# A change to a kernel

A Trainium2 kernel in raw Bass. Each change is traced through the code before it is run; then its result is given, and at the end why.

## The inputs

The reference program's inputs, by name, type and shape:

~~~text
x: float32 [4096, 128]
adj: float32 [4096, 4096]
L0_gnn_W: float32 [128, 128]
L0_gnn_b: float32 [128]
L1_gnn_gat_W: float32 [3, 128, 128]
L1_gnn_gat_a: float32 [3, 256, 1]
L1_gnn_edge_Wih: float32 [384, 128]
L1_gnn_edge_Whh: float32 [384, 128]
L1_gnn_edge_bih: float32 [384]
L1_gnn_edge_bhh: float32 [384]
L1_gnn_node_Wih: float32 [384, 128]
L1_gnn_node_Whh: float32 [384, 128]
L1_gnn_node_bih: float32 [384]
L1_gnn_node_bhh: float32 [384]
L2_gnn_W: float32 [128, 128]
L2_gnn_bias: float32 [128]
L2_gnn_b: float32 [1]
L3_gnn_evals: float32 [4096]
L3_gnn_t: float32 [1]
~~~

## The kernel

This version passes the check below. Parts that the changes do not touch are left out, as marked.

~~~python
from contextlib import ExitStack, contextmanager
import concourse.bass as bass
from concourse import mybir
ALU = mybir.AluOpType
ACT = mybir.ActivationFunctionType
F32 = mybir.dt.float32
BF16 = mybir.dt.bfloat16
I32 = mybir.dt.int32
AX_X = mybir.AxisListType.X
P = 128
N = 4096
D = 128
NT = N // P
HEADS = 3
RING = 4
LN_EPS = 1e-5
ALPHA = 0.2
BIG = float(2.0**100)
CH = 1024
TPC = CH // P
NCH = N // CH
# ... lines 22 to 29 left out
def wait_from(eng, sem, value):
    if not isinstance(value, int) or value > 0:
        eng.wait_ge(sem, value)
class Chain:
    def __init__(self, eng, sem):
        self.eng, self.sem, self.n = eng, sem, 0
# ... lines 36 to 39 left out
def build(nc, t_in, out, stop=99, force_signed=True):
    with ExitStack() as ctx:
        def sb(name, shape, dt=F32, c=ctx):
            return c.enter_context(nc.sbuf_tensor(name, shape, dt))
        live = []
        def sem(name):
            live.append(nc.alloc_semaphore(name=name))
            return live[-1]
        def next_layer():
            nc.clear_and_free_semaphores(live)
            live.clear()
            nc.all_engine_barrier()
        ps = ctx.enter_context(nc.psum_tensor("banks", [P, 8, 512], F32))
# ... lines 53 to 59 stand in the diff
        rstd = sb("rstd", [P, NT])
        diag = sb("diag", [P, NT])
        evals = sb("evals", [P, NT])
        tval = sb("tval", [P, 1])
        bval = sb("bval", [P, 1])
        x_dram = nc.dram_tensor("x_spill", [P, N], F32).ap()
        edge_dram = nc.dram_tensor("edge_spill", [P, N], F32).ap()
        sup_dram = nc.dram_tensor("support_spill", [P, N], F32).ap()
        e_dram = nc.dram_tensor("e_spill", [2 * HEADS, N], F32).ap()
# ... lines 69 to 71 left out
        def vc(k):
            return col[:, k * NT:(k + 1) * NT]
        def inverse_sqrt(dve, link, v, sq_in, sq_out, to_act, from_act):
            nc.vector.reciprocal(sq_in, v).then_inc(to_act, 1)
# ... lines 76 to 79 left out
            link(nc.vector.tensor_scalar(tmp, tmp, -0.5, 1.5, ALU.mult, ALU.add))
            link(nc.vector.tensor_tensor(v, tmp, sq_out, ALU.mult))
        def norm_dve(dve, link, y, to_act, from_act):
            for t in range(NT):
                last = nc.vector.bn_aggr(moments[:, 2 * t:2 * t + 2], stats[:, 6 * t:6 * t + 6])
            link(last)
            mean = moments[:, :].rearrange("p (t k) -> p k t", k=2)
            link(nc.vector.tensor_scalar(rstd[:, :], mean[:, 1, :], LN_EPS, None, ALU.add))
            inverse_sqrt(dve, link, rstd[:, :], vc(4), vc(5), to_act, from_act)
            for t in range(NT):
                last = nc.vector.tensor_scalar(y[:, t * P:(t + 1) * P], y[:, t * P:(t + 1) * P],
                                               moments[:, 2 * t:2 * t + 1], rstd[:, t:t + 1],
# ... lines 92 to 96 left out
        def pe_transposes(pe, src, s_tr, s_ev):
            for q in range(NT // 4):
                if q >= 2:
                    pe.wait_ge(s_ev, q - 1)
                for k in range(4):
                    t = 4 * q + k
                    last = nc.tensor.transpose(ps[:, q % 2, k * P:(k + 1) * P], src[:, t * P:(t + 1) * P],
                                               ident[:, :])
# ... lines 105 to 113 left out
        with ExitStack() as c01:
            x = sb("x0", [P, N], c=c01)
            g = sb("g", [P, N], c=c01)
            ring = [sb(f"ring0_{i}", [P, N], c=c01) for i in range(RING)]
            rowsum = sb("rowsum", [P, NT], c=c01)
            rinv = sb("rinv", [P, NT], c=c01)
            with ExitStack() as c0:
                w = sb("w0", [P, D], c=c0)
                b = sb("b0", [P, D], c=c0)
                xT = sb("xT0", [P, N], c=c0)
                s_id0, s_id, s_w, s_x = sem("id_memset"), sem("id_ready"), sem("w0_in"), sem("x_in")
# ... lines 125 to 128 left out
                with nc.Block() as block:
                    @block.sync
                    def _(sp):
# ... lines 132 to 137 left out
                        sp.dma_start(x[:, :].rearrange("p (t c) -> p t c", c=P), x_node).then_inc(s_x, 16)
                        def load(t, u, r):
                            wait_from(sp, s_rowused, t - RING + 1)
                            sp.dma_start(ring[u][:, :], adj[bass.ts(t, P), :]).then_inc(s_row[u], 16)
                        tiles(sp, load, RING)
                    @block.gpsimd
                    def _(pool):
# ... lines 145 to 158 stand in the diff
                            if q >= 2:
                                pe.wait_ge(s_xT, q - 1)
                            for k in range(4):
                                t = 4 * q + k
                                last = nc.tensor.transpose(ps[:, q % 2, k * P:(k + 1) * P], x[:, t * P:(t + 1) * P],
                                                           ident[:, :])
# ... lines 165 to 181 left out
                    def _(dve):
                        dve.wait_ge(s_w, 96)
                        for q in range(NT // 4):
                            dve.wait_ge(s_h, q + 1)
                            nc.vector.tensor_tensor(
# ... lines 187 to 189 left out
                                ALU.add).then_inc(s_hev, 1)
                        def row_sum(t, u, r):
                            dve.wait_ge(s_row[u], r * 16 + 16)
                            nc.vector.tensor_reduce(rowsum[:, bass.ds(t, 1)], ring[u][:, :], AX_X,
                                                    ALU.add).then_inc(s_rowused, 1)
                        tiles(dve, row_sum, RING)
# ... lines 196 to 198 left out
                        link(nc.vector.tensor_scalar(rinv[:, :], rowsum[:, :], 1.0, None, ALU.add))
                        link(nc.vector.tensor_scalar(vc(0), rinv[:, :], 0.0, None, ALU.is_equal))
                        link(nc.vector.tensor_tensor(rinv[:, :], rinv[:, :], vc(0), ALU.add))
                        inverse_sqrt(dve, link, rinv[:, :], vc(4), vc(5), s_ta, s_fa)
                        link(nc.vector.tensor_scalar(vc(0), vc(0), -1.0, 1.0, ALU.mult, ALU.add))
# ... lines 204 to 211 left out
            with nc.Block() as block:
# ... lines 213 to 236 left out
                def _(dve):
                    tmp = col[:, 0:P]
                    def residual(t, u, r):
                        dve.wait_ge(s_agg, t + 1)
                        nc.vector.tensor_tensor(tmp, ps[:, u % 2, 0:D], g[:, bass.ts(t, P)],
                                                ALU.add).then_inc(s_ev, 1)
                        dve.wait_ge(s_ev, t + 1)
                        nc.vector.scalar_tensor_tensor(out=x[:, bass.ts(t, P)], in0=tmp, scalar=rinv[:, bass.ds(t, 1)],
                                                       in1=x[:, bass.ts(t, P)], op0=ALU.mult,
                                                       op1=ALU.add).then_inc(s_c, 1)
                        dve.wait_ge(s_c, t + 1)
                        nc.vector.bn_stats(stats[:, bass.ts(t, 6)], x[:, bass.ts(t, P)]).then_inc(s_c2, 1)
# ... lines 249 to 252 left out
                    nc.vector.tensor_copy(col[:, 0:1], x[:, 0:1]).then_inc(s_sp, 1)
# ... lines 254 to 260 left out
        def gru(src, x, base, dst, wih, whh, bias, scale, own, steps, first_act=None, after_dve=None, sync=None):
            srcT, xT, pre, rz, cand, diff = own
            s_tr, s_tev, s_gate, s_pre, s_rz, s_nin, s_n, s_out, s_c = [sem(f"gru_{steps}_{k}") for k in (
# ... lines 264 to 290 left out
            def on_act(act):
                def body(q):
# ... lines 293 to 297 left out
                    nc.scalar.activation(rz3, pre3[:, :, 0:256], ACT.Tanh, scale=0.5).then_inc(s_rz, 1)
# ... lines 299 to 305 left out
            def on_dve(dve):
                def body(q):
                    dve.wait_ge(s_gate, q + 1)
                    nc.vector.tensor_tensor(pre3, ps[:, 2:6, :],
                                            bias[:, :].rearrange("p (a c) -> p a c", a=1).broadcast_to([P, 4, 512]),
                                            ALU.add).then_inc(s_pre, 1)
                    dve.wait_ge(s_pre, q + 1)
                    dve.wait_ge(s_rz, q + 1)
                    step = [0]
                    def link(ins):
                        step[0] += 1
                        ins.then_inc(s_c, 1)
# ... lines 318 to 320 left out
                    nc.vector.tensor_tensor(cand3, cand3, pre3[:, :, 256:384], ALU.add).then_inc(s_nin, 1)
# ... lines 322 to 336 left out
                    else:
                        nc.vector.tensor_copy(col[:, 0:1], diff[:, 0:1]).then_inc(s_c, 1)
# ... lines 339 to 352 left out
        with ExitStack() as c1:
# ... lines 354 to 357 left out
            with ExitStack() as ca:
# ... lines 359 to 421 left out
                with ExitStack() as cl:
# ... lines 423 to 428 left out
                    s_dz, s_pos, s_neg, s_ns, s_pn, s_rd = [sem(f"sums_{k}") for k in (
                        "diag_cleared", "positive", "negative", "ns_psum", "pn_psum", "read")]
                    with nc.Block() as block:
# ... lines 432 to 439 left out
                        def _(dve):
                            def masks(t, u, r):
                                dve.wait_ge(s_blk[u], r * 16 + 16)
                                d = ring[u][:, bass.ts(t, P)]
                                nc.vector.tensor_tensor(d, d, offdiag[:, :], ALU.mult).then_inc(s_dz, 1)
                                dve.wait_ge(s_dz, t + 1)
# ... lines 446 to 452 left out
                        def _(pe):
                            def sums(t, u, r):
                                pe.wait_ge(s_blk[u], r * 16 + 16)
                                pe.wait_ge(s_dz, t + 1)
# ... lines 457 to 471 left out
                        def _(act):
                            def keep(t, u, r):
# ... lines 474 to 476 left out
                                nc.scalar.copy(raw[:, bass.ts(t, 2 * UC)], ps[:, 2 + u, 0:2 * UC]).then_inc(s_rd, 1)
                            tiles(act, keep, R1)
                    s_c, s_any, s_anyc, s_e, s_ec, s_row, s_wr, s_pm, s_pt, s_pe_, s_z = [sem(f"score_{k}") for k in (
# ... lines 480 to 486 left out
                    with nc.Block() as block:
                        @block.vector
                        def _(dve):
# ... lines 490 to 515 left out
                            nc.vector.tensor_copy(cnt[:, :], cnt[:, :]).then_inc(s_e, 1)
# ... lines 517 to 519 left out
                        def _(pe):
                            pe.wait_ge(s_any, 1)
                            pe.wait_ge(s_e, 1)
                            nc.tensor.matmul(ps[0:1, 7, 0:1], cnt[:, :], onec[:, :], start=True, stop=True)\
                                .then_inc(s_anyc, 1)
                            nc.tensor.transpose(ps[0:HEADS * NT, 6, 0:P], esc[:, 0:HEADS * NT], ident[:, :])
                            nc.tensor.transpose(ps[0:HEADS * NT, 6, P:2 * P], esc[:, HEADS * NT:], ident[:, :])\
                                .then_inc(s_row, 1)
                            for q in range(NT // 4):
                                if q >= 2:
                                    pe.wait_ge(s_pe_, q - 1)
                                for k in range(4):
                                    t = 4 * q + k
                                    last = nc.tensor.transpose(
                                        ps[:, q % 2, :].bitcast(BF16)[:, k * P:(k + 1) * P], pcol[:, t * P:(t + 1) * P],
                                        identb[:, :])
# ... lines 536 to 550 left out
                with ExitStack() as cg:
# ... lines 552 to 556 left out
                    with nc.Block() as block:
# ... lines 558 to 573 left out
                        def _(dve):
# ... lines 575 to 577 left out
                            nc.vector.tensor_copy(col[:, 0:1], diag[:, 0:1]).then_inc(s_fin, 1)
            if stop == 2:
                with ExitStack() as cd:
                    x = sb("dbg", [P, N], c=cd)
# ... lines 582 to 587 left out
                            store_x(sp, x)
                return
            @contextmanager
            def only_if_signed(eng, signed):
                found = eng.alloc_register(f"negative_weights_{int(signed)}")
# ... lines 593 to 616 stand in the diff
                s_part, s_mcol, s_mtr, s_mrow, s_lt, s_x, s_r, s_b, s_num = [sem(f"gat_{k}") for k in (
# ... lines 618 to 626 stand in the diff
                    with eng.Fori(1, NT // 2 - 1) as r:
                        body(r * 2, 0, 2)
                        body(r * 2 + 1, 1, 2)
                    body(NT - 2, 0, 1)
                    body(NT - 1, 1, 0)
                with nc.Block() as block:
                    @block.sync
                    def _(sp):
                        with only_if_signed(sp, False):
                            for h in range(HEADS):
                                sp.dma_start(ebc[:, h * N:(h + 1) * N],
                                             e_dram[h:h + 1, :].broadcast_to([P, N])).then_inc(s_ebc, 16)
                            def rows(t):
                                for c in range(NCH):
                                    wait_from(sp, s_top, t * Q - NCH + c + 1)
                                    sp.dma_start(row[:, c * CH:(c + 1) * CH],
                                                 adj[bass.ts(t, P), c * CH:(c + 1) * CH]).then_inc(s_row, 16)
                            def store(t, u):
                                sp.wait_ge(s_es, t + 1)
                                sp.dma_start(sup_dram[:, bass.ts(t, P)], es[u][:, :]).then_inc(s_eout[u], 16)
                            rows(0)
                            for u in range(2):
                                sp.dma_start(blk[u][:, :], adjT[u]).then_inc(s_blk[u], 16)
                            rows(1)
                            rows(2)
                            def load(t, u, left):
                                if left:
                                    rows(t + 1)
                                sp.wait_ge(s_b, (t - 1) * Q)
                                sp.dma_start(blk[u][:, :], adjT[t]).then_inc(s_blk[u], 16)
                                store(t - 2, u)
                            blocks(sp, load, start=2)
                            for u in range(2):
                                store(NT - 2 + u, u)
                            for u in range(2):
                                sp.wait_ge(s_eout[u], 16 * NT // 2)
# ... lines 663 to 675 stand in the diff
                                nc.vector.tensor_tensor_reduce(score[:, slot * CH:(slot + 1) * CH],
                                                               row[:, c * CH:(c + 1) * CH],
                                                               ebc[:, h * N + c * CH:h * N + (c + 1) * CH], 1.0, -3.0e38,
                                                               ALU.add, ALU.max, mx[:, k:k + 1]).then_inc(s_top, 1)
                                if c < NCH - 1:
                                    return
                                dve.wait_ge(s_top, t * Q + k + 1)
                                nc.vector.tensor_reduce(nrem[:, h:h + 1], mx[:, h * NCH:(h + 1) * NCH], AX_X,
                                                        ALU.max).then_inc(s_top1, 1)
                                dve.wait_ge(s_top1, t * HEADS + h + 1)
                                nc.vector.tensor_scalar(nmax[u][:, h:h + 1], nrem[:, h:h + 1], -BIG / 2, -1.0, ALU.max,
                                                        ALU.mult).then_inc(s_nm, 1)
                            def slot_free(t, k):
                                wait_from(dve, s_den, t * Q + k + 1 - SLOTS)
                            def max_parts(t, u):
                                dve.wait_ge(s_nm, (t + 1) * HEADS)
                                wait_from(dve, s_mtr, t)
                                src = nmax[u]
                                n = 0
                                for k in range(PARTS):
                                    s0 = PARTS + k
                                    part = mcol[:, s0:s0 + 2 * (P + KROWS) + 1:P + KROWS]
                                    ins = nc.vector.tensor_copy(part, src[:, :])
                                    if k == PARTS - 1:
                                        ins.then_inc(s_mcol, 1)
                                        break
                                    n += 1
                                    ins.then_inc(s_part, 1)
                                    dve.wait_ge(s_part, t * 4 + n)
                                    n += 1
                                    nc.vector.tensor_tensor(nrem[:, :], src[:, :], part, ALU.subtract).then_inc(s_part, 1)
                                    dve.wait_ge(s_part, t * 4 + n)
                                    src = nrem
                            def clear_diagonal(t, u, r16):
                                dve.wait_ge(s_blk[u], r16)
                                d = blk[u][:, bass.ts(t, P)]
                                nc.vector.tensor_tensor(d, d, offdiag[:, :], ALU.mult).then_inc(s_dz, 1)
                            def weigh(t, u, q):
                                c = q % NCH
                                if q == 0:
                                    dve.wait_ge(s_dz, t + 1)
                                dve.wait_ge(s_r, t * Q + q + 1)
# ... lines 718 to 749 stand in the diff
                            nc.vector.memset(mcol[:, :], 0.0).then_inc(s_id2, 1)
                            dve.wait_ge(s_id2, 2)
                            for h in range(HEADS):
                                for k in range(PARTS):
                                    at = h * P + h * KROWS + k
                                    last = nc.vector.memset(mcol[:, at:at + 1], 1.0)
                            last.then_inc(s_init, 1)
# ... lines 757 to 788 stand in the diff
                    @block.tensor
                    def _(pe):
                        with only_if_signed(pe, False):
                            def exponents(t, u, q):
                                h, c = q // NCH, q % NCH
                                wait_from(pe, s_r, t * Q + q - 1)
                                if q == 0:
                                    pe.wait_ge(s_mrow, t + 1)
                                if h == 0:
                                    pe.wait_ge(s_lt, t * NCH + c + 1)
# ... lines 799 to 805 stand in the diff
                                        last = nc.tensor.matmul(ps[:, bank, k * P:(k + 1) * P], prow[:, j * P:(j + 1) * P],
                                                                mrow[u][:, h * P:(h + 1) * P], start=False, stop=True,
                                                                skip_group_check=True)
                                last.then_inc(s_x, 1)
                            def weighted_sum(t, u, q):
                                h, c = q // NCH, q % NCH
                                pe.wait_ge(s_b, t * Q + q + 1)
                                if q == 0:
                                    wait_from(pe, s_es, t - 1)
                                for k in range(TPC):
                                    j = c * TPC + k
                                    last = nc.tensor.matmul(ps[:, 4 + u, h * D:(h + 1) * D],
                                                            wgt[q % WGT][:, k * P:(k + 1) * P],
# ... lines 819 to 821 left out
                            def turn_max(t):
                                pe.wait_ge(s_mcol, t + 1)
                                wait_from(pe, s_mrow, t)
                                for h in range(HEADS):
                                    last = nc.tensor.transpose(ps[:, 6, :].bitcast(BF16)[:, h * P:(h + 1) * P],
                                                               mcol[:, h * P:(h + 1) * P], identb[:, :])
# ... lines 828 to 832 left out
                            def body(t, u, left):
                                for q in range(Q):
                                    if q + 2 < Q:
                                        exponents(t, u, q + 2)
                                    elif left:
                                        exponents(t + 1, 1 - u, q + 2 - Q)
                                    weighted_sum(t, u, q)
                                    if q == 3 and left:
                                        turn_max(t + 1)
                            blocks(pe, body)
                    @block.scalar
                    def _(act):
                        with only_if_signed(act, False):
# ... lines 846 to 859 stand in the diff
                                nc.scalar.copy(mrow[u][:, :], ps[:, 6, :].bitcast(BF16)[:, 0:HEADS * P]).then_inc(s_mrow, 1)
                            def body(t, u, left):
                                for q in range(Q):
                                    act.wait_ge(s_x, t * Q + q + 1)
# ... lines 864 to 878 stand in the diff
                                if t == 0:
                                    max_row(0, 0)
                                    for c in range(NCH):
                                        mask_chunk(0, 0, c)
                            blocks(act, body)
            with ExitStack() as cl:
                blk, row, pb, qb, score, wgt = [sb(f"signed_{k}", [P, N], c=cl) for k in (
                    "blk", "row", "p_row", "q_row", "score", "wgt")]
# ... lines 887 to 889 left out
                nmax, den, iden = [sb(f"signed_{k}", [P, 1], c=cl) for k in ("nmax", "den", "iden")]
                es = sb("signed_es", [P, D], c=cl)
                s_adj, s_sc, s_v0, s_v, s_nm, s_dg, s_mb, s_den, s_w, s_ex, s_wt, s_num, s_es, s_out = [
                    sem(f"signed_{k}") for k in (
                        "adj_in", "scores_in", "constants", "steps", "negmax", "max_diag", "max_row",
                        "den", "exponent", "expd", "weighted", "summed", "es", "es_out")]
# ... lines 896 to 903 left out
                with nc.Block() as block:
                    @block.sync
                    def _(sp):
                        def load(t):
                            wait_from(sp, s_wt, t * HEADS)
                            sp.dma_start(row[:, :], adj[bass.ts(t, P), :]).then_inc(s_adj, 16)
                            sp.dma_start(blk[:, :], adjT[t]).then_inc(s_adj, 16)
                            for h in range(HEADS):
                                wait_from(sp, s_w, t * HEADS + h)
                                sp.dma_start(pb[:, :], e_dram[h:h + 1, :].broadcast_to([P, N])).then_inc(s_sc, 16)
                                sp.dma_start(qb[:, :], e_dram[HEADS + h:HEADS + h + 1, :]
                                             .broadcast_to([P, N])).then_inc(s_sc, 16)
# ... lines 916 to 931 left out
                    def _(act):
                        def body(t):
                            for h in range(HEADS):
                                act.wait_ge(s_nm, t * HEADS + h + 1)
                                nc.scalar.activation(wgt[:, :], score[:, :], ACT.Exp, bias=nmax[:, 0:1],
                                                     accum_out=den[:, :]).then_inc(s_den, 1)
                                act.wait_ge(s_w, t * HEADS + h + 1)
                                nc.scalar.activation(score[:, :], score[:, :], ACT.Exp).then_inc(s_ex, 1)
                            act.wait_ge(s_es, t + 1)
                            act.dma_start(sup_dram[:, bass.ts(t, P)], es[:, :]).then_inc(s_out, 16)
                        each_tile(act, body, lambda: act.wait_ge(s_out, NT * 16))
                    @block.vector
                    def _(dve):
                        def body(t):
                            step = [0]
                            def link(ins):
                                step[0] += 1
                                ins.then_inc(s_v, 1)
                                dve.wait_ge(s_v, t * PER + step[0])
                            dve.wait_ge(s_adj, t * 32 + 32)
                            for m in (row, blk):
                                d = m[:, bass.ts(t, P)]
                                link(nc.vector.tensor_tensor(d, d, offdiag[:, :], ALU.mult))
                            s3, b3 = [m[:, :].rearrange("p (j i) -> p j i", i=P) for m in (score, blk)]
                            for h in range(HEADS):
# ... lines 957 to 969 left out
                                dve.wait_ge(s_den, t * HEADS + h + 1)
# ... lines 971 to 980 left out
                                nc.vector.tensor_tensor(score[:, :], score[:, :], qb[:, :], ALU.add).then_inc(s_w, 1)
                                dve.wait_ge(s_ex, t * HEADS + h + 1)
                                nc.vector.tensor_tensor(wgt[:, :], score[:, :], blk[:, :], ALU.mult).then_inc(s_wt, 1)
# ... lines 984 to 991 left out
                                ins = nc.vector.scalar_tensor_tensor(out=es[:, :], in0=ps[:, 1, 0:D],
# ... lines 993 to 996 left out
                                else:
                                    ins.then_inc(s_es, 1)
# ... lines 999 to 1004 left out
        with ExitStack() as c2:
            x = sb("x2", [P, N], c=c2)
            with ExitStack() as cg:
                x1, es, edge = [sb(f"node_{k}", [P, N], c=cg) for k in ("x1", "support", "edge")]
# ... lines 1009 to 1014 left out
                with nc.Block() as block:
                    @block.sync
                    def _(sp):
# ... lines 1018 to 1021 left out
                        sp.dma_start(es[:, :], sup_dram).then_inc(s_in, 16)
# ... lines 1023 to 1043 left out
            with ExitStack() as cl:
# ... lines 1045 to 1050 left out
                blk = [sb(f"blk2_{i}", [P, N], c=cl) for i in range(RING)]
# ... lines 1052 to 1089 left out
                s_x, s_t, s_r, s_b, s_num, s_d, s_ag = [sem(f"cos_{k}") for k in (
# ... lines 1091 to 1100 left out
                with nc.Block() as block:
                    @block.sync
                    def _(sp):
                        def load(t, u, last):
                            wait_from(sp, s_b, (t - RING + 1) * Q)
                            sp.dma_start(blk[u][:, :], adjT[t]).then_inc(s_blk[u], 16)
                        cos_tiles(sp, load)
                    @block.tensor
                    def _(pe):
                        def cosines(t, u, q):
# ... lines 1111 to 1116 left out
                            last.then_inc(s_x, 1)
# ... lines 1118 to 1137 left out
                    def _(act):
                        def tanh(t, q):
                            act.wait_ge(s_x, t * Q + q + 1)
# ... lines 1141 to 1157 left out
                    def _(dve):
                        def finish(t, u):
                            dve.wait_ge(s_num, (t + 1) * Q)
                            nc.vector.reciprocal(rec[:, :], ps[:, 4 + u % 2, D:D + 1]).then_inc(s_d, 1)
# ... lines 1162 to 1164 left out
                        def body(t, u, last):
                            for q in range(Q):
# ... lines 1167 to 1170 left out
                                nc.vector.tensor_tensor(wgt[q % 2][:, :], expd[q % 2][:, :],
                                                        blk[u][:, q * CH:(q + 1) * CH], ALU.mult).then_inc(s_b, 1)
# ... lines 1173 to 1179 left out
                with nc.Block() as block:
# ... lines 1181 to 1197 left out
                    def _(dve):
                        for q in range(NT // 4):
                            dve.wait_ge(s_l, q + 1)
                            y4 = x[:, q * 512:(q + 1) * 512]
                            nc.vector.tensor_tensor(y4, y4, ps[:, 2 + q % 2, :], ALU.add).then_inc(s_y, 1)
                            dve.wait_ge(s_y, 2 * q + 1)
                            nc.vector.tensor_tensor(y4.rearrange("p (k c) -> p k c", c=D),
                                                    y4.rearrange("p (k c) -> p k c", c=D),
                                                    b2b[:, :].rearrange("p (a c) -> p a c", a=1).broadcast_to([P, 4, D]),
                                                    ALU.add).then_inc(s_y, 1)
# ... lines 1208 to 1221 left out
            with ExitStack() as cl:
# ... lines 1223 to 1227 left out
                for half in range(2):
                    src, operand = (adjC, x) if half == 0 else (adjT, spec)
                    s_blk = [sem(f"heat{half}_blk_in{i}") for i in range(RING)]
                    s_sum, s_ev, s_st = [sem(f"heat{half}_{k}") for k in ("summed", "read", "stats")]
                    s_n, s_ta, s_fa, s_done = [sem(f"heat{half}_{k}") for k in ("norm", "root_in", "root_out", "done")]
                    with nc.Block() as block:
# ... lines 1234 to 1261 left out
                        def _(dve):
                            if half == 0:
# ... lines 1264 to 1268 left out
                                def scale(t, u, r):
                                    dve.wait_ge(s_sum, t + 1)
                                    nc.vector.tensor_scalar(spec[:, bass.ts(t, P)], ps[:, u % 2, 0:D],
                                                            coef[:, bass.ds(t, 1)], None, ALU.mult).then_inc(s_ev, 1)
                                tiles(dve, scale, RING)
                            else:
                                def residual(t, u, r):
                                    dve.wait_ge(s_sum, t + 1)
                                    xt = x[:, bass.ts(t, P)]
                                    nc.vector.tensor_tensor(xt, xt, ps[:, u % 2, 0:D], ALU.add).then_inc(s_ev, 1)
                                    dve.wait_ge(s_ev, t + 1)
                                    nc.vector.bn_stats(stats[:, bass.ts(t, 6)], xt).then_inc(s_st, 1)
# ... lines 1281 to 1283 left out
                                nc.vector.tensor_copy(col[:, 0:1], x[:, 0:1]).then_inc(s_done, 1)
def layouts(inp):
    import numpy as np
    adj = np.ascontiguousarray(inp["adj"])
    blk = adj.reshape(NT, P, NT, P)
# ... lines 1289 to 1328 left out
~~~

## The check

Each version is built for the chip and then run in the instruction-level simulator with its race detector on. The run must end, and the outputs must be finite and agree with the reference within bounds. A version can fail by a data race, a semaphore race, a deadlock, NaN or inf, wrong values, a read of memory that it has not written, or a refusal by the build. The simulator fills memory that was never written with NaN and refuses most reads of bytes that still belong to an earlier tile.

## Change 1, to the kernel above

~~~diff
--- before.py
+++ after.py
@@ -53,7 +53,6 @@
         ident = sb("ident", [P, P])
         identb = sb("identb", [P, P], BF16)
         offdiag = sb("offdiag", [P, P])
-        negdiag = sb("negdiag", [P, P])
         stats = sb("stats", [P, NT * 6])
         moments = sb("moments", [P, NT * 2])
         col = sb("col", [P, 8 * NT])
@@ -145,14 +144,13 @@
                         nc.gpsimd.memset(ident[:, :], 0.0).then_inc(s_id0, 1)
                         nc.gpsimd.memset(identb[:, :], 0.0).then_inc(s_id0, 1)
                         nc.gpsimd.memset(offdiag[:, :], 1.0).then_inc(s_id0, 1)
-                        nc.gpsimd.memset(negdiag[:, :], 0.0).then_inc(s_id0, 1)
-                        pool.wait_ge(s_id0, 4)
-                        for m, fill in ((ident, 1.0), (identb, 1.0), (offdiag, 0.0), (negdiag, -BIG)):
+                        pool.wait_ge(s_id0, 3)
+                        for m, fill in ((ident, 1.0), (identb, 1.0), (offdiag, 0.0)):
                             nc.gpsimd.affine_select(out=m[:, :], in_=m[:, :], compare_op=ALU.not_equal, fill=fill,
                                                     base=0, pattern=[[-1, P]], channel_multiplier=1).then_inc(s_id, 1)
                     @block.tensor
                     def _(pe):
-                        pe.wait_ge(s_id, 4)
+                        pe.wait_ge(s_id, 3)
                         pe.wait_ge(s_x, 16)
                         pe.wait_ge(s_w, 96)
                         for q in range(NT // 4):
@@ -593,24 +591,25 @@
                 eng.load(found, flag[0:1, 0:1])
                 with eng.If_eq(found, int(signed)):
                     yield
-            SLOTS, EXPD, WGT = 6, 3, 3
+            SLOTS, EXPD, WGT, LAG = 6, 3, 3, 5
             with ExitStack() as cl:
                 ebc = sb("ebc", [P, HEADS * N], c=cl)
                 blk = [sb(f"at{i}", [P, N], c=cl) for i in range(2)]
                 row = sb("row", [P, N], c=cl)
                 score = sb("score", [P, SLOTS * CH], c=cl)
-                maskT = sb("maskT", [P, N], BF16, c=cl)
+                maskT = [sb(f"maskT{i}", [P, N], BF16, c=cl) for i in range(2)]
                 expd = [sb(f"expd{i}", [P, CH], c=cl) for i in range(EXPD)]
                 wgt = [sb(f"wgt{i}", [P, CH], c=cl) for i in range(WGT)]
-                nbig = sb("minus_big_identity", [P, P], BF16, c=cl)
                 mcol = sb("mcol", [P, HEADS * P], BF16, c=cl)
                 mrow = [sb(f"mrow{i}", [P, HEADS * P], BF16, c=cl) for i in range(2)]
-                nmax = [sb(f"nmax{i}", [P, HEADS], c=cl) for i in range(2)]
-                nrem = sb("nrem", [P, HEADS], c=cl)
-                mx = sb("mx", [P, HEADS * NCH], c=cl)
-                den = sb("den", [P, HEADS * NT * NCH], c=cl)
-                iden = sb("iden", [P, HEADS], c=cl)
-                es = [sb(f"es{i}", [P, D], c=cl) for i in range(2)]
+                Q = HEADS * NCH
+                es = [col[:, i * D:(i + 1) * D] for i in range(2)]
+                den = [stats[:, i * Q:(i + 1) * Q] for i in range(2)]
+                mx = stats[:, 2 * Q:3 * Q]
+                nmax = [stats[:, 3 * Q + i * HEADS:3 * Q + (i + 1) * HEADS] for i in range(2)]
+                iden = [stats[:, 3 * Q + (2 + i) * HEADS:3 * Q + (3 + i) * HEADS] for i in range(2)]
+                nbig = moments[:, :].bitcast(BF16)
+                nrem = stats[:, 3 * Q + 4 * HEADS:3 * Q + 5 * HEADS]
                 s_ebc, s_row, s_mask, s_top, s_top1, s_nm, s_den = [sem(f"gat_{k}") for k in (
                     "ebc_in", "row_in", "mask_steps", "max", "head_max", "negmax", "den")]
                 s_blk = [sem(f"gat_blk_in{i}") for i in range(2)]
@@ -618,9 +617,8 @@
                     "part_steps", "mcol", "mcol_T", "mrow", "mask", "exponent", "expd", "weighted", "summed")]
                 s_e, s_es = sem("gat_es_steps"), sem("gat_es")
                 s_eout = [sem(f"gat_es_out{i}") for i in range(2)]
-                s_dz = sem("gat_diag_cleared")
+                s_dz, s_rz, s_inv = sem("gat_diag_cleared"), sem("gat_row_diag_cleared"), sem("gat_inverse_steps")
                 s_id2, s_init = sem("gat_init"), sem("gat_mcol_init")
-                Q = HEADS * NCH
                 def blocks(eng, body, start=0):
                     for t in range(start, 2):
                         body(t, t, 2)
@@ -663,13 +661,17 @@
                     @block.vector
                     def _(dve):
                         with only_if_signed(dve, False):
-                            def row_mask(t):
+                            def row_diagonal(t):
                                 dve.wait_ge(s_row, (t + 1) * 16 * NCH)
-                                nc.vector.tensor_scalar(row[:, :], row[:, :], 0.0, -BIG, ALU.is_equal,
+                                d = row[:, bass.ts(t, P)]
+                                nc.vector.tensor_tensor(d, d, offdiag[:, :], ALU.mult).then_inc(s_rz, 1)
+                            def row_mask(t, c):
+                                if c == 0:
+                                    dve.wait_ge(s_rz, t + 1)
+                                piece = row[:, c * CH:(c + 1) * CH]
+                                nc.vector.tensor_scalar(piece, piece, 0.0, -BIG, ALU.is_equal,
                                                         ALU.mult).then_inc(s_mask, 1)
-                                dve.wait_ge(s_mask, t * 2 + 1)
-                                d = row[:, bass.ts(t, P)]
-                                nc.vector.tensor_tensor(d, d, negdiag[:, :], ALU.add).then_inc(s_mask, 1)
+                                dve.wait_ge(s_mask, t * NCH + c + 1)
                             def row_piece(t, u, k):
                                 h, c = k // NCH, k % NCH
                                 slot = k % SLOTS
@@ -718,32 +720,32 @@
                                 wait_from(dve, s_num, t * Q + q + 1 - WGT)
                                 nc.vector.tensor_tensor(wgt[q % WGT][:, :], expd[q % EXPD][:, :], blk[u][:, c * CH:(c + 1) * CH],
                                                         ALU.mult).then_inc(s_b, 1)
+                            def inverse(t, u):
+                                dve.wait_ge(s_den, (t + 1) * Q)
+                                wait_from(dve, s_es, t - 1)
+                                nc.vector.tensor_reduce(iden[u][:, :], den[u].rearrange("p (h c) -> p h c", c=NCH), AX_X,
+                                                        ALU.add).then_inc(s_inv, 1)
+                                dve.wait_ge(s_inv, t * 3 + 1)
+                                nc.vector.tensor_scalar(iden[u][:, :], iden[u][:, :], 1e-30, float(HEADS),
+                                                        ALU.max, ALU.mult).then_inc(s_inv, 1)
+                                dve.wait_ge(s_inv, t * 3 + 2)
+                                nc.vector.reciprocal(iden[u][:, :], iden[u][:, :]).then_inc(s_inv, 1)
                             def combine(t, u):
-                                dve.wait_ge(s_den, (t + 1) * Q)
-                                wait_from(dve, s_es, t)
-                                nc.vector.tensor_reduce(iden[:, :], den[:, bass.ds(t * Q, Q)]
-                                                        .rearrange("p (h c) -> p h c", c=NCH), AX_X,
-                                                        ALU.add).then_inc(s_e, 1)
-                                dve.wait_ge(s_e, t * 5 + 1)
-                                nc.vector.tensor_scalar(iden[:, :], iden[:, :], 1e-30, float(HEADS),
-                                                        ALU.max, ALU.mult).then_inc(s_e, 1)
-                                dve.wait_ge(s_e, t * 5 + 2)
-                                nc.vector.reciprocal(iden[:, :], iden[:, :]).then_inc(s_e, 1)
-                                dve.wait_ge(s_e, t * 5 + 3)
+                                dve.wait_ge(s_inv, t * 3 + 3)
                                 dve.wait_ge(s_num, (t + 1) * Q)
                                 if not (isinstance(t, int) and t < 2):
                                     dve.wait_ge(s_eout[u], (t - u) * 8)
                                 for h in range(HEADS):
                                     a = ps[:, 4 + u, h * D:(h + 1) * D]
                                     if h == 0:
-                                        ins = nc.vector.tensor_scalar(es[u][:, :], a, iden[:, 0:1], None, ALU.mult)
+                                        ins = nc.vector.tensor_scalar(es[u][:, :], a, iden[u][:, 0:1], None, ALU.mult)
                                     else:
                                         ins = nc.vector.scalar_tensor_tensor(out=es[u][:, :], in0=a,
-                                                                             scalar=iden[:, h:h + 1], in1=es[u][:, :],
+                                                                             scalar=iden[u][:, h:h + 1], in1=es[u][:, :],
                                                                              op0=ALU.mult, op1=ALU.add)
                                     if h < HEADS - 1:
                                         ins.then_inc(s_e, 1)
-                                        dve.wait_ge(s_e, t * 5 + 4 + h)
+                                        dve.wait_ge(s_e, t * 2 + 1 + h)
                                     else:
                                         ins.then_inc(s_es, 1)
                             nc.vector.tensor_scalar(nbig[:, :], identb[:, :], -BIG, None, ALU.mult).then_inc(s_id2, 1)
@@ -757,32 +759,41 @@
                             dve.wait_ge(s_init, 1)
                             dve.wait_ge(s_ebc, 16 * HEADS)
                             for t in range(2):
-                                row_mask(t)
-                                dve.wait_ge(s_mask, t * 2 + 2)
+                                row_diagonal(t)
                                 for k in range(Q):
+                                    if k < NCH:
+                                        row_mask(t, k)
                                     slot_free(t, k)
                                     row_piece(t, t, k)
                                 max_parts(t, t)
                                 if t == 0:
                                     clear_diagonal(0, 0, 16)
                             def body(t, u, left):
+                                later = not (isinstance(t, int) and t == 0)
                                 for q in range(Q):
-                                    pieces = {0: [], 1: [0], 2: [1, 2]}.get(q, [q]) if left == 2 else []
+                                    pieces = {0: [], Q - 4: [Q - 5, Q - 4]}.get(q, [q - 1 if q < Q - 4 else q])
+                                    if left < 2:
+                                        pieces = []
+                                    if pieces and pieces[0] < NCH:
+                                        row_mask(t + 2, pieces[0])
                                     for k in pieces:
                                         slot_free(t + 2, k)
-                                    if q == 1 and left == 2:
-                                        dve.wait_ge(s_mask, (t + 2) * 2 + 2)
                                     weigh(t, u, q)
-                                    if q == 0 and not (isinstance(t, int) and t == 0):
-                                        combine(t - 1, 1 - u)
-                                    if q == 0 and left == 2:
-                                        row_mask(t + 2)
+                                    if q == 0:
+                                        if left and later:
+                                            max_parts(t + 1, 1 - u)
+                                        if left == 2:
+                                            row_diagonal(t + 2)
                                     for k in pieces:
                                         row_piece(t + 2, u, k)
-                                    if q == 6 and left:
+                                    if q == 4 and left:
                                         clear_diagonal(t + 1, 1 - u, (t + 1 - (1 - u)) * 8 + 16)
-                                    if q == Q - 1 and left == 2:
-                                        max_parts(t + 2, u)
+                                    if q == 5 and later:
+                                        combine(t - 1, 1 - u)
+                                    if q == 1 and not later:
+                                        inverse(0, 0)
+                                    if q == 7 and left:
+                                        inverse(t + 1, 1 - u)
                                 if not left:
                                     combine(t, u)
                             blocks(dve, body)
@@ -799,7 +810,7 @@
                                 for b in range(CH // 512):
                                     bank = 2 * (q % 2) + b
                                     nc.tensor.matmul(ps[:, bank, :], nbig[:, :],
-                                                     maskT[:, c * CH + b * 512:c * CH + (b + 1) * 512],
+                                                     maskT[u][:, c * CH + b * 512:c * CH + (b + 1) * 512],
                                                      start=True, stop=False, skip_group_check=True)
                                     for k in range(4):
                                         j = c * TPC + b * 4 + k
@@ -846,14 +857,16 @@
                             def row_sum(t, u, k):
                                 slot = k % SLOTS
                                 act.wait_ge(s_nm, t * HEADS + k // NCH + 1)
+                                if k == 0:
+                                    wait_from(act, s_inv, (t - 1) * 3)
                                 piece = score[:, slot * CH:(slot + 1) * CH]
                                 nc.scalar.activation(piece, piece, ACT.Exp, bias=nmax[u][:, k // NCH:k // NCH + 1],
-                                                     accum_out=den[:, bass.ds(t * Q + k, 1)]).then_inc(s_den, 1)
+                                                     accum_out=den[u][:, k:k + 1]).then_inc(s_den, 1)
                             def mask_chunk(t, u, c):
                                 if c == 0:
                                     act.wait_ge(s_dz, t + 1)
-                                wait_from(act, s_x, t * Q - NCH + c + 1)
-                                nc.scalar.activation(maskT[:, c * CH:(c + 1) * CH], blk[u][:, c * CH:(c + 1) * CH],
+                                    wait_from(act, s_x, (t - 1) * Q)
+                                nc.scalar.activation(maskT[u][:, c * CH:(c + 1) * CH], blk[u][:, c * CH:(c + 1) * CH],
                                                      ACT.Relu, scale=-2.0**126, bias=1.0).then_inc(s_lt, 1)
                             def max_row(t, u):
                                 act.wait_ge(s_mtr, t + 1)
@@ -864,15 +877,15 @@
                                     wait_from(act, s_b, t * Q + q + 1 - EXPD)
                                     nc.scalar.activation(expd[q % EXPD][:, :], ps[:, 2 * (q % 2):2 * (q % 2) + 2, :]
                                                          .rearrange("p a c -> p (a c)"), ACT.Exp).then_inc(s_r, 1)
-                                    if q < NCH:
+                                    if q < LAG:
                                         if left and not (isinstance(t, int) and t == 0):
-                                            row_sum(t + 1, 1 - u, q + Q - NCH)
+                                            row_sum(t + 1, 1 - u, q + Q - LAG)
                                     elif left == 2:
-                                        row_sum(t + 2, u, q - NCH)
+                                        row_sum(t + 2, u, q - LAG)
                                     if q == 4 and left:
                                         max_row(t + 1, 1 - u)
-                                    if q >= Q - NCH and left:
-                                        mask_chunk(t + 1, 1 - u, q - (Q - NCH))
+                                    if 6 <= q < 6 + NCH and left:
+                                        mask_chunk(t + 1, 1 - u, q - 6)
                             for t in range(2):
                                 for k in range(Q):
                                     row_sum(t, t, k)
~~~

### Trace

1. The diff, hunk by hunk.
   - `negdiag` is dropped. The gpsimd memsets and selects go from 4 to 3, and the waits on `s_id0` and `s_id` become 3.
   - `LAG = 5` is new and `maskT` becomes two buffers. `es` moves into `col`; `den`, `mx`, `nmax`, `iden`, `nrem` move into `stats`; `nbig` moves into `moments` as BF16.
   - `s_rz` and `s_inv` are added, and `Q` is defined earlier.
   - `row_mask` is split into `row_diagonal` and four chunk masks.
   - `inverse` is split out of `combine`, and `s_e` drops to 2 steps a tile.
   - The vector body is reordered. The tensor engine reads `maskT[u]`. The scalar engine's `row_sum` and `mask_chunk` get new waits and positions.

2. Views. `stats` has 32*6 = 192 columns. With Q = 12, `den` takes 0–24, `mx` 24–36, `nmax` 36–42, `iden` 42–48 and `nrem` 48–51, all disjoint. `col` has 256 columns, and `es` takes exactly 2*128. `moments` has 64 F32 columns, which is 128 BF16 columns, the width of `nbig`. Does an earlier value in them have to survive? The printed norm code computes its statistics before using them, and later layers rewrite `stats` with `bn_stats`. The other printed uses of `col` are scratch or ordering copies. The signed path allocates its own `es`, `nmax`, `den`, `iden`. Closed on the printed lines.

3. Space. Growth is 8192 bytes for the second `maskT`, less `negdiag` 512, `den` 1536, `es` 1024, `nbig` 256 and about 100 of small tiles: roughly 4.7 KiB. Allocations of the enclosing scope are left out (lines 354–357), so no total can be formed.

4. Constants. Three memsets give `s_id0` = 3 and three selects give `s_id` = 3, matching both changed waits. No printed line still names `negdiag`. `nbig` and the `mcol` memset make `s_id2` = 2, awaited before `mcol` is finished, so the `s_mcol`, `s_mtr`, `s_mrow` chain carries `nbig` to the first exponent matmul.

5. Row masks. `d` times `offdiag` zeroes the diagonal, then `is_equal` times `-BIG` masks it; formerly a masked diagonal was -2 BIG at most, so the maximum and exponentials agree. `row_mask(t, 0)` waits `s_rz >= t + 1`, and each chunk waits `s_mask >= t * NCH + c + 1` before its read. Tile 0 waits 1..4, tile 2 waits 9..12, tile 31 ends at 128 = 32*4. Can a reload hit a chunk too early? `rows(t)` chunk c waits `s_top >= t*12 - 3 + c`, which is piece 8+c of tile t-1, its last reader. Closed.

6. Piece schedule in a body with `left == 2`: q=0 none; q=1..7 give 0..6; q=8 gives 7 and 8; q=9..11 give 9..11. All 12 appear once. Masks 0..3 fall at q=1..4, each before the first piece of its chunk. `max_parts` covers 0 and 1 in the prologue, then t+1 at q=0 of bodies 1..30, so tiles 2..31. `inverse` covers 0 at body 0 q=1, then 1..31 at q=7 of bodies 0..30. `combine` covers 0..30 at q=5 of bodies 1..31, and 31 at the end.

7. Does the slot ring deadlock with the new lag? `slot_free(t+2, k)` needs `s_den >= (t+2)*12 + k - 5`.
   - k=0 at q=1 needs `row_sum(t+1, 6)`, done by the scalar engine in body t-1 at q=11, since k = q-5.
   - k=1 at q=2 needs `row_sum(t+1, 7)`, scalar q=0. k=5 at q=6 needs number 11, scalar q=4.
   - k=6 at q=7 needs `row_sum(t+2, 0)`, scalar q=5. It needs `s_nm` of head 0, set by piece 3 at vector q=4, and `s_b >= tQ+3`.
   - k=8 at q=8, before `weigh(t, 8)`, needs `row_sum(t+2, 2)`, scalar q=7. That exponential needs `s_b >= tQ+5` and `s_x` for q=7, issued by the tensor engine at its q=5 after `weighted_sum(t, 4)`. Both precede vector q=8.
   - k=10 at q=10 needs number 4, scalar q=9, which needs head 1's maximum from piece 7 at vector q=8.
   - k=11 needs number 5, scalar q=10.
   
   Body 0 begins with 24 row sums done. The prologue's piece 6 of tile 1 needs `row_sum(1, 0)`, which follows `max_row(0, 0)` and the masks; `max_parts(0)` and `clear_diagonal(0)` come before tile 1. No cycle.

8. `den[u]` reuse. `row_sum(t+2, 0)` waits `s_inv >= (t+1)*3`, meaning `inverse(t)` has finished. Body 0 needs 3, met at vector q=1 before the waits at q=7; body 1 needs 6, met in body 0 at q=7. The wait sits only at k=0, and later row sums follow in queue; ScalarE is strict FIFO, as the Trainium skill states. `inverse(t+1)` at q=7 waits `s_den >= (t+2)*12`, scalar q=4. Ordered both ways.

9. `iden[u]` and `es[u]`. `inverse(t+1)` waits `s_es >= t`, which is `combine(t-1)` at q=5 of the same body, ahead of q=7. `combine(t-1)` waits `s_inv >= 3t`, from body t-2, or body 0 when t=1. Its `s_e` waits are 2t+1 and 2t+2 for two increments. `s_eout[u] >= (t - u) * 8` is 16 per earlier store: `combine(31)` needs 240 = 15 stores, tiles 1..29.

10. Does a later `combine` stall the sync queue? `load(t+1)` issues `rows(t+2)`, then block t+1, then waits in `store(t-1)`. `clear_diagonal(t+1)` at q=4 needs only the block, before that store; q=5 then releases it. `row_diagonal(t+2)` at q=0 needs the previous `store(t-2)`, released in body t-1. Body 31 follows with no load behind. Closed.

11. PSUM. `combine(t-1)` reads bank 4+(1-u) while the tensor engine writes 4+u. `weighted_sum(t+1, 0)` waits `s_es >= t`, so the bank is not overwritten before q=5. The scalar engine stays on banks 0–3 and 6.

12. `maskT`. `mask_chunk(t+1, 0)` waits `s_x >= tQ`, the last exponent matmul of tile t-1, which read the same buffer. It runs at scalar q=6..9, after `s_dz` from vector q=4, and `exponents(t+1, 0)` at tensor q=10 finds `s_lt`. `max_row(t+1)` at scalar q=4 follows `turn_max(t+1)` at tensor q=3, whose `s_mcol` comes from vector q=0.

13. `nmax[1-u]` is read by `max_parts(t+1)` at q=0 and by `row_sum(t+1, 11)` at scalar q=4. Its next write is `row_piece(t+3, 3)` in body t+1, after the vector engine's `s_den` wait in `inverse(t+1)`. `nrem` is rewritten only by later vector instructions in the same queue, and each value is awaited before its reader.

14. Weighing. Every counter agrees, through tile 31, and no wait faces backwards. The riskiest new access is the reuse of `den[u]` two tiles later, closed by `wait_from(act, s_inv, (t - 1) * 3)`. What remains is the unseen space total and the unseen uses of the shared scratch. The forecast is that the version passes.

Verdict before the run: it passes the check (chance of passing: 86 in 100).

### Result

The version passed the check.

## Why change 1 passed

A near version failed with a data race:

~~~text
RaceCondition: Single-core race (core 0)
WRITE(stats) without proper synchronization with prior op READ(stats) which is DVE instruction #673, but this WRITE is only synchronized with DVE instructions through #672.
Prior Instruction I-2847 : DVE TensorScalarPtr wait:S[gat_es_steps]>=2 out=[dt.float32@col_set:[[256, 128], [1, 128]]] in=[dt.float32@banks_set+2304:[[4096, 128], [1, 128]], dt.float32@stats_set+44:[[192, 128], [1, 1]], dt.float32@col_set:[[256, 128], [1, 128]]] op0=AluOpType.mult reverse0=False op1=AluOpType.add reverse1=False apply_transpose=False is_tensor_scalar_addr=False is_scalar_tensor_tensor=True is_tensor_tensor_scan=False negate_second_output=False  update:S[gat_es]++1
[cut]
~~~

From that version to this one:

~~~diff
--- before.py
+++ after.py
@@ -723,4 +723,5 @@
                             def inverse(t, u):
                                 dve.wait_ge(s_den, (t + 1) * Q)
+                                wait_from(dve, s_es, t - 1)
                                 nc.vector.tensor_reduce(iden[u][:, :], den[u].rearrange("p (h c) -> p h c", c=NCH), AX_X,
                                                         ALU.add).then_inc(s_inv, 1)
~~~

The tightest point is the reuse of `iden[u]` two tiles later. In the body for t = 1, `combine(0, 0)` runs at q = 5 and `inverse(2, 0)` at q = 7, and both use `iden[0]`. `inverse` holds `wait_from(dve, s_es, t - 1)`; for tile 2 that is `s_es` >= 1, which the last instruction of `combine(0, 0)` supplies.

The near version lacks only that line. Its prior read, I-2847, waits `gat_es_steps` >= 2 and updates `gat_es`, so it is the h = 2 step of tile 0. It reads `stats_set+44`: `nmax` starts at column 36, `iden[0]` at 42, and h = 2 gives 44. The writer is cut off; likely it is the `tensor_reduce` of `inverse(2, 0)`. It is ordered only through #672, one short of that read, #673. The earlier `s_e` wait reaches the h = 1 step, and pieces 5 and 6, issued in between, return before any wait on `s_top`.

The deciding rule comes from the message: a Vector write after a Vector read of the same bytes needs a wait or an explicit drain reaching that read; queue order is not enough. Before the change, `wait_from(dve, s_es, t)` in `combine` protected the single `iden`.

On a chip. No chip run of this version is shown, and a pass in the simulator leaves that open.

The trace in hindsight. The forecast was right. Step 9 decided it: "`inverse(t+1)` waits `s_es >= t`, which is `combine(t-1)`" is exactly the order the near version lost. Recounted, step 9 changes its t midway: 2t+1 and 2t+2 are the `s_e` waits of `combine(t)`, while those of `combine(t-1)` are 2t-1 and 2t.

Step 13 leans on "later vector instructions in the same queue" for `nrem`; for its rewrite by the `tensor_reduce` in `row_piece`, a line that orders the reuse is `dve.wait_ge(s_top, t * Q + k + 1)`. Step 14 ranked the `den[u]` reuse riskiest, while the near run broke on `iden`.

Steps 2 and 3 rested on left-out lines. The pass settles, for the simulator, the space total and the shared scratch in `col`, `stats` and `moments`.

To carry over. When a per-tile scratch buffer is doubled and its writer is moved into a separate routine on the same Vector queue, check that a wait or an explicit drain before the writer reaches the last reader from two tiles before, not only that reader's intermediate steps.
